# A change to a kernel

A Trainium2 kernel in Tile. Each change is traced through the code before it is run; then its result is given, and at the end why.

## The inputs

From the reference program:

~~~python
kernel_name = 'mk_prb_d2_jaxref_r4_e6f30c'
~~~

The reference program's inputs, by name, type and shape:

~~~text
L0_attn_x: float32 [8, 512, 256]
L0_attn_Wq: float32 [256, 1024]
L0_attn_bq: float32 [1024]
L0_attn_Wk: float32 [256, 1024]
L0_attn_bk: float32 [1024]
L0_attn_Wv: float32 [256, 1024]
L0_attn_bv: float32 [1024]
L0_attn_Wo: float32 [1024, 256]
L0_attn_bo: float32 [256]
L0_ffn_weight_int8: int8 [256, 256]
L0_ffn_weight_scale: float32 [256, 1]
L0_ffn_bias: float32 [256]
L1_attn_compare_left: float32 [256, 64]
L1_attn_compare_right: float32 [256, 64]
L1_attn_threshold: float32 [1]
L1_attn_gate_bias: float32 [1]
L1_ffn_W_r: float32 [256, 256]
L1_ffn_W_k: float32 [256, 256]
L1_ffn_W_v: float32 [256, 256]
L1_ffn_mu_r: float32 [256]
L1_ffn_mu_k: float32 [256]
~~~

## The kernel

This version passes the check below.

~~~python
from contextlib import ExitStack
import concourse.bass as bass
import concourse.tile as tile
from concourse import mybir
from concourse.masks import make_causal_mask, make_identity
from concourse._compat import with_exitstack
F32 = mybir.dt.float32
BF16 = mybir.dt.bfloat16
I8 = mybir.dt.int8
AF = mybir.ActivationFunctionType
ALU = mybir.AluOpType
AX = mybir.AxisListType
PSUM = bass.MemoryType.PSUM
P = 128
B, S, D = 8, 512, 256
H, L = 16, 64
NT = S // P
NK = D // P
NG = H // 4
NP = H // 2
KC = 64
WARM = 13
LN_EPS = 1e-5
Q_EPS = 1e-5
MASKED = -8e9
BIG = 3.0e38
Q = 32
NH = NP // 4
UNITS = ((15,), (14, 0), (13, 1), (12, 2), (11, 3), (10, 4), (9, 5), (8, 6), (7,))
RUNS = (UNITS[0:2], UNITS[2:4], UNITS[4:6], UNITS[6:8], UNITS[8:9])
PLACE = {i: n for n, i in enumerate(i for us in UNITS for i in us)}
BIAS = 2 * S
TURNS = BIAS + 3 * NP
ROUND = 12582912.0
@with_exitstack
def two_layers(
    ctx: ExitStack, tc, x, turns, Wq, Wk, Wv, Wo, w8, rows, sides, second, gates, out,
):
    nc = tc.nc
    const = ctx.enter_context(tc.tile_pool(name="const", bufs=1))
    big = ctx.enter_context(tc.tile_pool(name="big", bufs=2))
    small = ctx.enter_context(tc.tile_pool(name="small", bufs=8))
    xpool = ctx.enter_context(tc.tile_pool(name="xpool", bufs=1))
    far = ctx.enter_context(tc.tile_pool(name="far", bufs=1, space=bass.MemoryType.DRAM))
    ps = ctx.enter_context(tc.tile_pool(name="ps", bufs=8, space=PSUM))
    def bank(name):
        return ps.tile([P, S], F32, tag="b", name=name)
    def whole(name, columns=S):
        t = big.tile([P, NK * (S + 1)], F32, tag="big", name=name)
        return t[:, : NK * columns].rearrange("p (k n) -> p k n", k=NK)
    def tokens(b):
        return x[b].rearrange("(t p) c -> p t c", p=P)
    def output_tile(name):
        return xpool.tile([P, NT, D], F32, tag="x1", name=name, bufs=3)
    x1_far = [far.tile([P, NT * D], F32, name=f"x1f_{b}") for b in range(B)]
    xn_far = [far.tile([P, NK * S], F32, name=f"xnf_{b}") for b in range(B)]
    def load_x(b, parts=1):
        t = xpool.tile([P, NT, D], F32, tag="x", name=f"x_{b}")
        for h in range(parts):
            rows = slice(h * NT // parts, (h + 1) * NT // parts)
            nc.sync.dma_start(t[:, rows, :], tokens(b)[:, rows, :])
        return t
    cs = const.tile([P, TURNS], F32, name="cs")
    wqkv = [const.tile([P, NG, NK, 4 * L], F32, name=f"w{n}") for n in "qkv"]
    def load_group(which, g, n=1):
        nc.sync.dma_start(wqkv[which][:, g : g + n], (Wq, Wk, Wv)[which][:, g : g + n])
    x_next = [load_x(0, 2)]
    load_group(0, 0)
    load_group(1, 0)
    nc.sync.dma_start(cs, turns)
    load_group(0, 1)
    load_group(1, 1)
    load_group(2, 0, 2)
    load_group(0, 2, 2)
    load_group(1, 2, 2)
    load_group(2, 2, 2)
    ident = const.tile([P, P], F32, name="ident")
    make_identity(nc, ident)
    warm = bank("warm")
    for _ in range(WARM):
        nc.tensor.matmul(warm[:, :P], ident, ident, start=True, stop=True)
    cmask = const.tile([P, S], F32, name="cmask")
    nc.gpsimd.memset(cmask, 0.0)
    for j in range(4):
        own = cmask[j * Q : j * Q + Q, S - Q :]
        nc.gpsimd.affine_select(
            out=own, in_=own, compare_op=ALU.is_ge, fill=MASKED, base=0,
            pattern=[[-1, Q]], channel_multiplier=1,
        )
    mhalf = const.tile([P, NT], F32, name="mhalf")
    nc.gpsimd.memset(mhalf, -0.5)
    crl = const.tile([P, NK, 2 * KC], F32, name="crl")
    w2 = wqkv[1].rearrange("p g k n -> p (g k n)")[:, : 3 * NK * D].rearrange(
        "p (j k n) -> p j k n", j=3, k=NK
    )
    gs = const.tile([P, 2 * NK + 2], F32, name="gs")
    nmus = const.tile([P, 2 * NK], F32, name="nmus")
    tg = gs[:, 2 * NK :]
    w8b = const.tile([P, NK, D], BF16, name="w8b")
    rw = const.tile([P, 3, D], F32, name="rw")
    bob = rw[:, 1, :]
    xs = const.tile([P, 2], F32, name="xs")
    def load_second():
        nc.scalar.dma_start(crl, sides.rearrange("(k p) n -> p k n", p=P))
        nc.scalar.dma_start(gs, gates)
    def spread_second():
        nc.vector.tensor_scalar(crl[:, :, :KC], crl[:, :, :KC], 1.0 / D**0.5, None, ALU.mult)
        nc.vector.tensor_scalar(nmus, gs[:, : 2 * NK], -1.0, 1.0, ALU.mult, ALU.add)
    def statistics(src, name, parts=1):
        st = small.tile([P, NT, 6], F32, tag="st", name=f"st_{name}", bufs=2)
        mv = small.tile([P, NT, 2], F32, tag="mv", name=f"mv_{name}", bufs=2)
        ve = small.tile([P, NT], F32, tag="ve", name=f"ve_{name}", bufs=2)
        rstd = small.tile([P, NT], F32, tag="rstd", name=f"rstd_{name}", bufs=2)
        for h in range(parts):
            rows = slice(h * NT // parts, (h + 1) * NT // parts)
            for t in range(NT)[rows]:
                nc.vector.bn_stats(st[:, t, :], src[:, t, :])
            for t in range(NT)[rows]:
                nc.vector.bn_aggr(mv[:, t, :], st[:, t, :])
            nc.vector.tensor_scalar(ve[:, rows], mv[:, rows, 1], LN_EPS, None, ALU.add)
            nc.gpsimd.tensor_tensor(rstd[:, rows], ve[:, rows], mhalf[:, rows], ALU.pow)
        return mv, rstd
    def normalise(src, dst, stats):
        mv, rstd = stats
        for t in range(NT):
            nc.vector.tensor_scalar(
                dst[:, t, :], src[:, t, :], mv[:, t, 0:1], rstd[:, t : t + 1],
                ALU.subtract, ALU.mult,
            )
    x1s = {}
    def fetch_output(b, dst):
        x1s[b] = dst
        nc.sync.dma_start(dst.rearrange("p t n -> p (t n)"), x1_far[b])
    def fetch_input(b, r):
        nc.sync.dma_start(r.rearrange("p a n -> p (a n)"), xn_far[b])
        return r
    def quantise(b, r, xq):
        r = r.rearrange("p a n -> p (a n)")
        xq_ = xq.rearrange("p k n -> p (k n)")
        nc.vector.tensor_scalar(r, r, xs[:, 1:2], ROUND, ALU.mult, ALU.add)
        nc.vector.tensor_scalar(xq_, r, -ROUND, -128.0, ALU.add, ALU.max)
        nc.vector.tensor_scalar(xq_, xq_, 127.0, None, ALU.min)
    def add_quantised(b, half, xq, u):
        rows = slice(2 * half, 2 * half + 2)
        acc = bank(f"acc_{b}_{half}").rearrange("p (j n) -> p j n", j=2)
        for j in range(2):
            tok = bass.ts(2 * half + j, P)
            for k in range(NK):
                nc.tensor.matmul(
                    acc[:, j, :], xq[:, k, tok], w8b[:, k, :], start=(k == 0), stop=(k == NK - 1)
                )
        u = u.rearrange("p (j n) -> p j n", j=2)
        for j in range(2):
            nc.vector.scalar_tensor_tensor(
                u[:, j, :], acc[:, j, :], xs[:, 0:1], rw[:, 0, :], ALU.mult, ALU.mult
            )
        nc.gpsimd.tensor_tensor(x1s[b][:, rows, :], x1s[b][:, rows, :], u, ALU.add)
    xns, xts, mixed, lr, pcs, sums = {}, {}, {}, {}, {}, {}
    def norm(b, dst):
        xns[b] = dst
        stats = statistics(x1s[b], f"b{b}")
        return lambda: normalise(x1s[b], dst, stats)
    def turn_input(b, dst):
        nc.vector.memset(dst[:, :, 0:1], 0.0)
        for k in range(NK):
            pb = bank(f"pyt_{b}_{k}")
            for t in range(NT):
                nc.tensor.transpose(
                    pb[:, bass.ts(t, P)], xns[b][:, t, bass.ts(k, P)], ident
                )
            nc.scalar.copy(dst[:, k, 1:], pb)
        xts[b] = dst
    def sides_of(b, one, two):
        pb = bank(f"plr_{b}")
        for k in range(NK):
            nc.tensor.matmul(
                pb, crl[:, k, :], xts[b][:, k, 1:], start=(k == 0), stop=(k == NK - 1)
            )
        nc.scalar.copy(one, pb)
        nc.sync.dma_start(two[:KC, :], one[KC:, :])
        nc.sync.dma_start(two[KC:, :], one[:KC, :])
        lr[b] = one, two
    first_sides = wqkv[0].rearrange("p g k n -> p (g k n)")[:, : 2 * S].rearrange(
        "p (t s) -> p t s", t=2
    )
    with ExitStack() as c0:
        c0.enter_context(tc.manual_schedule())
        def pool(name, bufs, **kw):
            return c0.enter_context(tc.tile_pool(name=name, bufs=bufs, **kw))
        work = pool("work", 1)
        qk = pool("qk", 4)
        prob = pool("prob", 4)
        attp = pool("att", 4)
        away = pool("away", 2, space=bass.MemoryType.DRAM)
        def line(name):
            return work.tile([P, S], F32, tag="w", name=name, bufs=2)
        wo = work.tile([P, NP, D], F32, name="wo")
        rest = {}
        def load_rest():
            rest[0] = work.tile([P, NK, D // 4], mybir.dt.int32, tag="xq", name="w8i")
            for dst, src in (
                (wo, Wo.rearrange("(c p) n -> p c n", p=P)),
                (rest[0], w8.rearrange("(k p) n -> p k n", p=P)),
                (rw, rows.to_broadcast([P, 3 * D]).rearrange("p (r n) -> p r n", r=3)),
            ):
                nc.scalar.dma_start(dst, src)
        def spread_rest():
            nc.vector.tensor_copy(w8b, rest.pop(0).bitcast(I8))
            nc.gpsimd.tensor_tensor(bob, bob, rw[:, 2, :], ALU.add)
        xnT = {}
        amax = work.tile([P, B], F32, name="amax")
        normed, seen = {}, {}
        def look_at(b):
            xt = x_next.pop(0)
            seen[b] = xt, statistics(xt, f"a{b}", parts=2 if b == 0 else 1)
        def prepare(b):
            xt, stats = seen.pop(b)
            normalise(xt, xt, stats)
            normed[b] = xt
        def transpose_x(b):
            xn = normed.pop(b)
            xnT[b] = whole(f"xnT_{b}")
            for k in range(NK):
                pb = bank(f"pxt_{b}_{k}")
                for t in range(NT):
                    nc.tensor.transpose(
                        pb[:, bass.ts(t, P)], xn[:, t, bass.ts(k, P)], ident
                    )
                nc.scalar.copy(xnT[b][:, k, :], pb)
            nc.sync.dma_start(xn_far[b], xnT[b].rearrange("p k n -> p (k n)"))
            nc.vector.tensor_reduce(
                amax[:, b : b + 1], xn, AX.XY, ALU.max, apply_absolute_value=True
            )
        spread = {}
        def greatest():
            m = small.tile([P, 1], F32, tag="m", name="m", bufs=1)
            nc.vector.tensor_reduce(m, amax, AX.X, ALU.max)
            spread[0] = line("mm")[:, :P]
            nc.vector.tensor_copy(spread[0], m.to_broadcast([P, P]))
        def scale_of_x():
            pb = bank("pmax")
            nc.tensor.transpose(pb[:, :P], spread.pop(0), ident)
            g = small.tile([P, 1], F32, tag="g", name="g", bufs=1)
            nc.vector.tensor_reduce(g, pb[:, :P], AX.X, ALU.max)
            nc.vector.tensor_scalar(xs[:, 0:1], g, 1.0 / 127.0, Q_EPS, ALU.mult, ALU.max)
            nc.vector.reciprocal(xs[:, 1:2], xs[:, 0:1])
        atts = {}
        def fetch(b):
            x1s[b] = output_tile(f"x1_{b}")
            nc.sync.dma_start(x1s[b], tokens(b))
        def add_biases(b):
            for t in range(NT):
                nc.gpsimd.tensor_tensor(x1s[b][:, t, :], x1s[b][:, t, :], bob, ALU.add)
        def finish(at):
            b, g = divmod(at, NH)
            for half in range(2):
                rows = slice(2 * half, 2 * half + 2)
                pw = bank(f"pw_{at}_{half}").rearrange("p (j n) -> p j n", j=2)
                for j in range(2):
                    tok = bass.ts(2 * half + j, P)
                    for p in range(4):
                        nc.tensor.matmul(
                            pw[:, j, :], atts[at, p][:, tok], wo[:, 4 * g + p, :],
                            start=(p == 0), stop=(p == 3),
                        )
                nc.vector.tensor_tensor(x1s[b][:, rows, :], pw, x1s[b][:, rows, :], ALU.add)
            if g == NH - 1:
                nc.sync.dma_start(x1_far[b], x1s[b].rearrange("p t n -> p (t n)"))
        heads_of, vs = {}, {}
        evicted, stores = {}, {}
        def project_qk(at, which):
            b, g = divmod(at, NG)
            w = wqkv[which]
            l, y = (
                work.tile([P, 2, S], F32, tag=tag, name=f"{tag}_{at}_{which}", bufs=2) for tag in "ly"
            )
            for t in range(2):
                pb = bank(f"pq_{at}_{which}_{t}")
                for k in range(NK):
                    nc.tensor.matmul(
                        pb, w[:, g, k, bass.ts(t, P)], xnT[b][:, k, :],
                        start=(k == 0), stop=(k == NK - 1),
                    )
                bias = BIAS + which * NP + 2 * g + t
                nc.scalar.activation(l[:, t, :], pb, AF.Identity, bias=cs[:, bias : bias + 1])
            for n in range(4):
                nc.sync.dma_start(y[bass.ts(n ^ 1, Q)], l[bass.ts(n, Q)])
            evicted[at, which] = l, y
        def turn_qk(at, which):
            l, y = evicted.pop((at, which))
            h = qk.tile([P, 2, S], F32, tag=f"h{which}", name=f"h_{at}_{which}")
            for dst, src, table in ((h, l, cs[:, :S]), (y, y, cs[:, S : 2 * S])):
                nc.vector.tensor_tensor(
                    dst, src, table[:, None, :].to_broadcast([P, 2, S]), ALU.mult
                )
            nc.gpsimd.tensor_tensor(h, h, y, ALU.add)
            heads_of[at, which] = h
        def project_v(at):
            b, g = divmod(at, NH)
            stores[at] = away.tile([4, P, NT * P], F32, tag="v", name=f"va_{at}")
            for half in range(2):
                v = work.tile([P, 4, 2, P], F32, tag="v", name=f"v_{at}_{half}", bufs=2)
                for j in range(2):
                    pb = bank(f"pv_{at}_{half}_{j}")
                    for k in range(NK):
                        nc.tensor.matmul(
                            pb.rearrange("p (g n) -> p g n", g=2),
                            xnT[b][:, k, bass.ts(2 * half + j, P)],
                            wqkv[2][:, 2 * g : 2 * g + 2, k, :],
                            start=(k == 0), stop=(k == NK - 1),
                        )
                    nc.scalar.copy(v[:, :, j, :], pb.rearrange("p (r n) -> p r n", r=4))
                nc.sync.dma_start(
                    stores[at][:, :, half * 2 * P : half * 2 * P + 2 * P].rearrange("r p n -> p r n"),
                    v.rearrange("p r t n -> p r (t n)"),
                )
        def load_v(at):
            there = stores.pop(at)
            vs[at] = work.tile([P, 4, NT, P], F32, tag="vr", name=f"vr_{at}")
            for j in range(4):
                nc.sync.dma_start(
                    vs[at][j * Q : j * Q + Q].rearrange("p c t n -> p c (t n)"),
                    there[j].rearrange("(c k) n -> k c n", c=4),
                )
        scored, chances, turned, sums_of, weighed = {}, {}, {}, {}, {}
        def scores(at, run):
            for us in RUNS[run]:
                banks = [bank(f"sc_{at}_{us[0]}_{e}") for e in range(2)]
                col = 0
                for i in us:
                    n = Q * (i + 1)
                    scored[at, i] = [b[:, col : col + n] for b in banks]
                    for j in range(4):
                        q, k = (heads_of[2 * at + j // 2, which] for which in range(2))
                        for e in range(2):
                            rows = slice(e * L, e * L + L)
                            nc.tensor.matmul(
                                scored[at, i][e][j * Q : j * Q + Q, :],
                                q[rows, j % 2, bass.ts(i, Q)], k[rows, j % 2, :n],
                                start=True, stop=True,
                            )
                    col += n
        def soften(at, run):
            if at not in sums_of:
                sums_of[at] = [
                    small.tile([P, 2 * len(PLACE)], F32, tag=f"{n}16", name=f"{n}_{at}", bufs=2)
                    for n in ("nm", "sm", "rs")
                ]
            nm, sm, _ = sums_of[at]
            for us in RUNS[run]:
                p = prob.tile([P, 2, S], F32, tag="p", name=f"p_{at}_{us[0]}")
                col = 0
                for i in us:
                    n = Q * (i + 1)
                    chances[at, i] = p[:, :, col : col + n]
                    for e, sc in enumerate(scored.pop((at, i))):
                        c = 2 * PLACE[i] + e
                        nc.vector.tensor_tensor_reduce(
                            p[:, e, col : col + n], sc, cmask[:, S - n :], -1.0 / L**0.5, BIG,
                            ALU.add, ALU.min, nm[:, c : c + 1],
                        )
                        nc.scalar.activation(
                            p[:, e, col : col + n], p[:, e, col : col + n], AF.Exp,
                            bias=nm[:, c : c + 1], scale=-1.0, accum_out=sm[:, c : c + 1],
                        )
                    col += n
        def divide(at, run):
            _, sm, rs = sums_of[at]
            for us in RUNS[run]:
                first = 2 * PLACE[us[0]]
                which = slice(first, first + 2 * len(us))
                nc.vector.reciprocal(rs[:, which], sm[:, which])
                for i in us:
                    for e in range(2):
                        c = 2 * PLACE[i] + e
                        p = chances[at, i][:, e, :]
                        nc.gpsimd.tensor_scalar(p, p, rs[:, c : c + 1], 1.0, ALU.mult, ALU.mult)
        def pitch(c):
            return NT * 4 - 4 * c - 1
        def turn(at, run):
            if at not in turned:
                turned[at] = [
                    prob.tile([P, 2, 4 * pitch(c) + 1, Q], F32, tag=f"t{c}", name=f"t_{at}_{c}", bufs=1)
                    for c in range(NT)
                ]
            for i in (i for us in RUNS[run] for i in us):
                p = chances.pop((at, i))
                for c in range(i // 4 + 1):
                    n = min(4, i + 1 - 4 * c)
                    at_ = i - 4 * c
                    nc.vector.transpose(
                        turned[at][c][:, :, at_ : at_ + (n - 1) * pitch(c) + 1 : pitch(c), :],
                        p[:, :, c * P : c * P + n * Q].rearrange("p e (c n) -> p e c n", n=Q),
                    )
        def weigh(at):
            t = turned.pop(at)
            banks = [bank(f"av_{at}_{j}") for j in range(4)]
            for i in range(S // Q):
                c, m = divmod(i, 4)
                for j in range(4):
                    rows = slice(j * Q, j * Q + Q)
                    for e in range(2):
                        nc.tensor.matmul(
                            banks[j][e * L : e * L + L, i * Q :],
                            vs[at][rows, m, c, bass.ts(e, L)],
                            t[c][rows, e, m * pitch(c) + m : m * pitch(c) + NT * 4 - 4 * c, :],
                            start=(i == 0), stop=(i == S // Q - 1),
                        )
            weighed[at] = banks
        def keep_weighed(at):
            g = at % NH
            for j, av in enumerate(weighed.pop(at)):
                atts[at, j] = attp.tile([P, S], F32, tag="att", name=f"att_{at}_{j}")
                bv = BIAS + 2 * NP + 4 * g + j
                nc.scalar.activation(atts[at, j], av, AF.Identity, bias=cs[:, bv : bv + 1])
        last = B * NH - 1
        def project(at, which):
            for half in range(2):
                project_qk(2 * at + half, which)
        look_at(0)
        prepare(0)
        transpose_x(0)
        x_next.append(load_x(1))
        project_qk(0, 0)
        project_qk(0, 1)
        turn_qk(0, 0)
        project_qk(1, 0)
        turn_qk(0, 1)
        project_qk(1, 1)
        turn_qk(1, 0)
        project_v(0)
        turn_qk(1, 1)
        load_v(0)
        project_qk(2, 0)
        look_at(1)
        prepare(1)
        project_qk(2, 1)
        for at in range(last + 2):
            b, g = divmod(at, NH)
            run = at <= last
            ahead = at + 1 <= last
            late = last - 1 <= at <= last
            if g == 0 and run:
                fetch(b)
            if late:
                fetch_output(at - last + 1, output_tile(f"x1e_{at}"))
            if last - 2 <= at < last:
                xnl = fetch_input(
                    at - last + 2, xpool.tile([P, NT, D], F32, tag="x", name=f"xnl_{at}")
                )
            if run:
                scores(at, 0)
            if at >= 1:
                turn(at - 1, 4)
            if run:
                soften(at, 0)
            if at == 0:
                turn_qk(2, 0)
                load_rest()
                load_second()
            else:
                weigh(at - 1)
                keep_weighed(at - 1)
            if ahead:
                turn_qk(2 * at + 2, 1)
            if 0 < at <= last:
                load_v(at)
            if run:
                divide(at, 0)
            if at == 0:
                project_qk(3, 1)
                project_qk(3, 0)
            elif ahead:
                turn_qk(2 * at + 3, 1)
            if run:
                scores(at, 1)
                soften(at, 1)
            if at == 0:
                turn_qk(3, 1)
                turn_qk(3, 0)
            if run:
                turn(at, 0)
            if g == 1 and b + 2 < B:
                look_at(b + 2)
            if run:
                divide(at, 1)
            if 0 < at < last:
                project(at + 1, 0)
            if run:
                scores(at, 2)
                soften(at, 2)
            if 0 < at < last:
                turn_qk(2 * at + 2, 0)
            if run:
                turn(at, 1)
                divide(at, 2)
            if g == 1 and b + 2 < B:
                prepare(b + 2)
            if late:
                finish(at - 1)
            elif ahead:
                project_v(at + 1)
            if run:
                scores(at, 3)
                soften(at, 3)
            if 0 < at < last:
                turn_qk(2 * at + 3, 0)
            if run:
                turn(at, 2)
                divide(at, 3)
            if g == 0 and b + 1 < B:
                transpose_x(b + 1)
                if b + 2 < B:
                    x_next.append(load_x(b + 2))
            if at >= 1 and not late:
                finish(at - 1)
            if at == last:
                for half in range(2):
                    add_quantised(1, half, xq, line(f"u_1_{half}"))
                first_norm()
                turn_input(0, whole("yt_0", S + 1))
            if run:
                scores(at, 4)
                soften(at, 4)
                turn(at, 3)
            if at + 2 <= last:
                project(at + 2, 1)
            elif ahead:
                project_v(at + 1)
            if run:
                divide(at, 4)
            if at == 0:
                spread_rest()
                spread_second()
            if g == 0 and run:
                add_biases(b)
            if at == last - 3:
                greatest()
            elif at == last - 2:
                scale_of_x()
                xq = work.tile([P, NK, S], BF16, tag="xq", name="xq_0")
                quantise(0, xnl, xq)
            elif at == last - 1:
                for half in range(2):
                    add_quantised(0, half, xq, line(f"u_0_{half}"))
                xq = work.tile([P, NK, S], BF16, tag="xq", name="xq_1")
                quantise(1, xnl, xq)
                nc.sync.dma_start(w2, second.rearrange("j (k p) n -> p j k n", p=P))
                first_norm = norm(0, whole("yn_0").rearrange("p k (t n) -> p (k t) n", n=D))
            elif at == last:
                second_norm = norm(1, xpool.tile([P, NT, D], F32, tag="x", name="yn_1"))
                sides_of(0, first_sides[:, 0, :], first_sides[:, 1, :])
                second_norm()
    with ExitStack() as c1:
        c1.enter_context(tc.manual_schedule(engines={mybir.EngineType.PE}))
        def pool(name, bufs, **kw):
            return c1.enter_context(tc.tile_pool(name=name, bufs=bufs, **kw))
        act = pool("act", 2)
        def fetch_late(b):
            fetch_output(b, act.tile([P, NT, D], F32, tag="x1", name=f"x1l_{b}", bufs=4))
            xq = act.tile([P, NK, S], BF16, tag="xq", name=f"xq_{b}")
            quantise(b, fetch_input(b, act.tile([P, NK, S], F32, tag="xnl", name=f"xnl_{b}")), xq)
            return xq
        def complete(b, xq):
            for half in range(2):
                add_quantised(b, half, xq, act.tile([P, S], F32, tag="u", name=f"u_{b}_{half}"))
        def mix(b):
            xt, mixed[b] = xts[b], []
            for s in (1, 0):
                mx = act.tile([P, NK, S], F32, tag=f"mix{s}", name=f"mix_{b}_{s}")
                for k in range(NK):
                    nc.scalar.activation(
                        mx[:, k, :], xt[:, k, :S], AF.Copy, scale=nmus[:, s * NK + k : s * NK + k + 1]
                    )
                    nc.vector.scalar_tensor_tensor(
                        mx[:, k, :], xt[:, k, 1:], gs[:, s * NK + k : s * NK + k + 1], mx[:, k, :],
                        ALU.mult, ALU.add,
                    )
                mixed[b].append(mx)
        def compare(b):
            one, two = lr.pop(b)
            es = act.tile([P, NT, S], F32, tag="e", name=f"e_{b}")
            nm = small.tile([P, NT], F32, tag="nm4", name=f"nm4_{b}", bufs=2)
            nb = small.tile([P, NT], F32, tag="nb4", name=f"nb4_{b}", bufs=2)
            sm = small.tile([P, NT], F32, tag="sm4", name=f"sm4_{b}", bufs=2)
            rs = small.tile([P, NT], F32, tag="rs4", name=f"rs4_{b}", bufs=2)
            cs_ = [bank(f"c_{b}_{i}") for i in range(NT)]
            for i in range(NT):
                left, right = (one, two) if i % 2 == 0 else (two, one)
                rows = slice(i % 2 * KC, i % 2 * KC + KC)
                nc.tensor.matmul(
                    cs_[i], left[rows, bass.ts(i, P)], right[rows, :], start=True, stop=True
                )
            for i, c in enumerate(cs_):
                nc.vector.tensor_reduce(nm[:, i : i + 1], c, AX.X, ALU.max, negate=True)
                if i % 2:
                    two_ = slice(i - 1, i + 1)
                    nc.vector.tensor_scalar(
                        nb[:, two_], nm[:, two_], tg[:, 1:2], tg[:, 1:2], ALU.subtract, ALU.add
                    )
            for i, c in enumerate(cs_):
                e = es[:, i, :]
                nc.scalar.activation(
                    e, c, AF.Exp, bias=nb[:, i : i + 1], accum_out=sm[:, i : i + 1]
                )
                nc.vector.scalar_tensor_tensor(
                    e, c, tg[:, 0:1], e, ALU.is_gt, ALU.mult
                )
            nc.vector.reciprocal(rs, sm)
            pcs[b], sums[b] = es, rs
        def key(b):
            xk = mixed[b][0]
            kk = act.tile([P, NK, S], F32, tag="kk", name=f"kk_{b}")
            for m in range(NK):
                pb = bank(f"pk_{b}_{m}")
                for k in range(NK):
                    nc.tensor.matmul(
                        pb, w2[:, 1, k, bass.ts(m, P)], xk[:, k, :],
                        start=(k == 0), stop=(k == NK - 1),
                    )
                nc.scalar.activation(kk[:, m, :], pb, AF.Relu)
                nc.gpsimd.tensor_tensor(kk[:, m, :], kk[:, m, :], kk[:, m, :], ALU.mult)
            return kk
        def gate(b):
            xr = mixed.pop(b)[1]
            r = act.tile([P, NT, D], F32, tag="r", name=f"gate_{b}")
            for half in range(2):
                pb = bank(f"pg_{b}_{half}").rearrange("p (j n) -> p j n", j=2)
                for j in range(2):
                    for k in range(NK):
                        nc.tensor.matmul(
                            pb[:, j, :], xr[:, k, bass.ts(2 * half + j, P)], w2[:, 0, k, :],
                            start=(k == 0), stop=(k == NK - 1),
                        )
                nc.scalar.activation(r[:, 2 * half : 2 * half + 2, :], pb, AF.Sigmoid)
            return r
        def value(b, r, kk):
            x1 = x1s[b]
            for half in range(2):
                rows = slice(2 * half, 2 * half + 2)
                pb = bank(f"pvv_{b}_{half}").rearrange("p (j n) -> p j n", j=2)
                for j in range(2):
                    for k in range(NK):
                        nc.tensor.matmul(
                            pb[:, j, :], kk[:, k, bass.ts(2 * half + j, P)], w2[:, 2, k, :],
                            start=(k == 0), stop=(k == NK - 1),
                        )
                nc.vector.tensor_tensor(r[:, rows, :], pb, r[:, rows, :], ALU.mult)
                nc.gpsimd.tensor_tensor(r[:, rows, :], r[:, rows, :], x1[:, rows, :], ALU.add)
        def end(b, r):
            es, rs, xn = pcs.pop(b), sums.pop(b), xns.pop(b)
            y = act.tile([P, NT, D], F32, tag="y", name=f"y_{b}")
            pt = act.tile([P, NT, NT, P], F32, tag="ptc", name=f"ptc_{b}")
            for i in range(NT):
                tr = bank(f"trc_{b}_{i}").rearrange("p (m n) -> p m n", m=NT)
                for m in range(NT):
                    nc.tensor.transpose(tr[:, m, :], es[:, i, bass.ts(m, P)], ident)
                if i % 2 == 0:
                    nc.scalar.copy(pt[:, i], tr)
                else:
                    nc.vector.tensor_copy(pt[:, i], tr)
            each = 1 if b == B - 1 else 2
            dst = out[b].rearrange("(t p) c -> p t c", p=P)
            for at in range(0, NT, each):
                po = bank(f"po_{b}_{at}").rearrange("p (j n) -> p j n", j=2)
                for j in range(each):
                    for m in range(NT):
                        nc.tensor.matmul(
                            po[:, j, :], pt[:, at + j, m, :], xn[:, m, :],
                            start=(m == 0), stop=(m == NT - 1),
                        )
                for j in range(each):
                    i = at + j
                    nc.vector.scalar_tensor_tensor(
                        y[:, i, :], po[:, j, :], rs[:, i : i + 1], r[:, i, :],
                        ALU.mult, ALU.add,
                    )
                nc.sync.dma_start(dst[:, at : at + each, :], y[:, at : at + each, :])
        mix(0)
        xq = fetch_late(2)
        for b in range(B):
            compare(b)
            kk = key(b)
            if b + 1 < B:
                turn_input(b + 1, act.tile([P, NK, S + 1], F32, tag="xt", name=f"yt_{b + 1}"))
            r = gate(b)
            if b + 1 < B:
                sides_of(
                    b + 1, act.tile([P, S], F32, tag="lr", name=f"lr_{b + 1}"),
                    act.tile([P, S], F32, tag="rl", name=f"rl_{b + 1}"),
                )
            value(b, r, kk)
            if b + 2 < B:
                complete(b + 2, xq)
            if b + 3 < B:
                xq = fetch_late(b + 3)
            if b + 1 < B:
                mix(b + 1)
            if b + 2 < B:
                norm(b + 2, act.tile([P, NT, D], F32, tag="xn", name=f"yn_{b + 2}", bufs=3))()
            end(b, r)
def _layouts(i):
    import numpy as np
    def groups(a):
        return np.asarray(a).reshape(NK, P, NG, 4 * L).transpose(1, 2, 0, 3)
    def heads(a, n):
        return np.asarray(a).reshape(n, H, L // 2, 2).transpose(0, 1, 3, 2).reshape(n, H * L)
    def cols(a):
        return np.asarray(a).reshape(-1, P).T
    def side(names, axis):
        return np.concatenate([np.asarray(i[n]) for n in names], axis=axis)
    angle = np.arange(S, dtype=np.float32)[None, :] * (
        np.float32(1.0)
        / np.float32(10000.0) ** (np.float32(2.0) * np.arange(L // 2, dtype=np.float32) / np.float32(L))
    )[:, None]
    return {
        "x": i["L0_attn_x"],
        "turns": np.concatenate(
            [np.tile(np.cos(angle), (4, 1)),
             np.tile(np.concatenate([-np.sin(angle), np.sin(angle)]), (2, 1)),
             cols(heads(i["L0_attn_bq"], 1)), cols(heads(i["L0_attn_bk"], 1)), cols(i["L0_attn_bv"])],
            axis=1,
        ),
        "Wq": groups(heads(i["L0_attn_Wq"], D)), "Wk": groups(heads(i["L0_attn_Wk"], D)),
        "Wv": groups(i["L0_attn_Wv"]), "Wo": i["L0_attn_Wo"],
        "w8": np.ascontiguousarray(np.asarray(i["L0_ffn_weight_int8"]).T).view(np.int32),
        "rows": np.concatenate(
            [np.asarray(i[n]).reshape(1, D) for n in ("L0_ffn_weight_scale", "L0_ffn_bias", "L0_attn_bo")],
            axis=1,
        ),
        "sides": side(("L1_attn_compare_left", "L1_attn_compare_right"), 1),
        "second": np.stack([np.asarray(i[f"L1_ffn_W_{n}"]).T for n in "rkv"]),
        "gates": np.concatenate(
            [cols(i["L1_ffn_mu_r"]), cols(i["L1_ffn_mu_k"]),
             np.tile(side(("L1_attn_threshold", "L1_attn_gate_bias"), 0).reshape(1, 2), (P, 1))],
            axis=1,
        ),
    }
def kernel(**inputs):
    import numpy as np
    import concourse.bacc as bacc
    from concourse.bass_utils import run_bass_kernel_spmd
    nc = bacc.Bacc("TRN2", target_bir_lowering=False, num_devices=1)
    arrays, args = {}, []
    for name, a in _layouts(inputs).items():
        a = np.ascontiguousarray(a)
        arrays[f"in_{name}"] = a
        args.append(
            nc.dram_tensor(f"in_{name}", a.shape, mybir.dt.from_np(a.dtype), kind="ExternalInput").ap()
        )
    args.append(nc.dram_tensor("out_0", (B, S, D), F32, kind="ExternalOutput").ap())
    with tile.TileContext(nc) as tc:
        two_layers(tc, *args)
    r = run_bass_kernel_spmd(nc, [arrays], core_ids=[0])
    return r.results[0]["out_0"]
~~~

## The check

Each version is built for the chip and then run in the instruction-level simulator with its race detector on. The run must end, and the outputs must be finite and agree with the reference within bounds. A version can fail by a data race, a semaphore race, a deadlock, NaN or inf, wrong values, a read of memory that it has not written, or a refusal by the build. The simulator fills memory that was never written with NaN and refuses most reads of bytes that still belong to an earlier tile. Tile gives a tile its slot at its first write; tiles of one tag take their slots in the order in which the code first writes them, while other ready work may be reordered; a deadlock over slots is found when the kernel is built. The race detector takes semaphore waits and drains, with what follows from them, as order. Queue order serves between TensorE's matmuls and transposes, except in the row-tile case below; on another engine it does not order a compute instruction's write after an earlier compute instruction's read, whatever the distance. It also counts as data races, when nothing orders them, two engines on one PSUM bank and 32-partition quadrant, reads included; two matmuls from different row tiles of one tiling mode into one bank and quadrant; and two Pool instructions in which different Q7 cores both read or both write the same 16 partitions, the cores being counted from each operand's start partition. A wait on an engine's compute instruction covers its earlier compute instructions. Most reads of SBUF or PSUM bytes last written under another tensor's name are refused, padding included.

## Change 1, to the kernel above

~~~diff
--- before.py
+++ after.py
@@ -71,9 +71,6 @@
     load_group(0, 1)
     load_group(1, 1)
     load_group(2, 0, 2)
-    load_group(0, 2, 2)
-    load_group(1, 2, 2)
-    load_group(2, 2, 2)
     ident = const.tile([P, P], F32, name="ident")
     make_identity(nc, ident)
     warm = bank("warm")
@@ -137,9 +134,9 @@
     def quantise(b, r, xq):
         r = r.rearrange("p a n -> p (a n)")
         xq_ = xq.rearrange("p k n -> p (k n)")
-        nc.vector.tensor_scalar(r, r, xs[:, 1:2], ROUND, ALU.mult, ALU.add)
-        nc.vector.tensor_scalar(xq_, r, -ROUND, -128.0, ALU.add, ALU.max)
-        nc.vector.tensor_scalar(xq_, xq_, 127.0, None, ALU.min)
+        nc.gpsimd.tensor_scalar(r, r, xs[:, 1:2], ROUND, ALU.mult, ALU.add)
+        nc.gpsimd.tensor_scalar(xq_, r, -ROUND, -128.0, ALU.add, ALU.max)
+        nc.gpsimd.tensor_scalar(xq_, xq_, 127.0, 127.0, ALU.min, ALU.min)
     def add_quantised(b, half, xq, u):
         rows = slice(2 * half, 2 * half + 2)
         acc = bank(f"acc_{b}_{half}").rearrange("p (j n) -> p j n", j=2)
@@ -217,6 +214,9 @@
             xt, stats = seen.pop(b)
             normalise(xt, xt, stats)
             normed[b] = xt
+            nc.vector.tensor_reduce(
+                amax[:, b : b + 1], xt, AX.XY, ALU.max, apply_absolute_value=True
+            )
         def transpose_x(b):
             xn = normed.pop(b)
             xnT[b] = whole(f"xnT_{b}")
@@ -228,9 +228,6 @@
                     )
                 nc.scalar.copy(xnT[b][:, k, :], pb)
             nc.sync.dma_start(xn_far[b], xnT[b].rearrange("p k n -> p (k n)"))
-            nc.vector.tensor_reduce(
-                amax[:, b : b + 1], xn, AX.XY, ALU.max, apply_absolute_value=True
-            )
         spread = {}
         def greatest():
             m = small.tile([P, 1], F32, tag="m", name="m", bufs=1)
@@ -420,139 +417,154 @@
         look_at(0)
         prepare(0)
         transpose_x(0)
-        x_next.append(load_x(1))
         project_qk(0, 0)
         project_qk(0, 1)
         turn_qk(0, 0)
         project_qk(1, 0)
         turn_qk(0, 1)
+        x_next.append(load_x(1))
         project_qk(1, 1)
         turn_qk(1, 0)
         project_v(0)
         turn_qk(1, 1)
-        load_v(0)
-        project_qk(2, 0)
         look_at(1)
         prepare(1)
         project_qk(2, 1)
-        for at in range(last + 2):
+        for which in range(3):
+            load_group(which, 2, 2)
+        project_qk(2, 0)
+        scores(0, 0)
+        soften(0, 0)
+        turn_qk(2, 1)
+        divide(0, 0)
+        project_qk(3, 1)
+        load_v(0)
+        load_rest()
+        load_second()
+        project_qk(3, 0)
+        scores(0, 1)
+        turn_qk(2, 0)
+        soften(0, 1)
+        turn(0, 0)
+        divide(0, 1)
+        for at in range(last):
             b, g = divmod(at, NH)
-            run = at <= last
-            ahead = at + 1 <= last
-            late = last - 1 <= at <= last
-            if g == 0 and run:
-                fetch(b)
-            if late:
-                fetch_output(at - last + 1, output_tile(f"x1e_{at}"))
-            if last - 2 <= at < last:
-                xnl = fetch_input(
-                    at - last + 2, xpool.tile([P, NT, D], F32, tag="x", name=f"xnl_{at}")
-                )
-            if run:
+            two = at + 2 <= last
+            if at >= 1:
+                if g == 0:
+                    fetch(b)
+                if at in (last - 3, last - 2):
+                    s_ = at - last + 3
+                    fetch_output(s_, output_tile(f"x1e_{s_}"))
+                    xnl = fetch_input(s_, work.tile([P, NK, S], F32, tag="xnl", name=f"xnl_{s_}"))
                 scores(at, 0)
-            if at >= 1:
                 turn(at - 1, 4)
-            if run:
                 soften(at, 0)
-            if at == 0:
-                turn_qk(2, 0)
-                load_rest()
-                load_second()
-            else:
+                if at == last - 3:
+                    scale_of_x()
                 weigh(at - 1)
                 keep_weighed(at - 1)
-            if ahead:
                 turn_qk(2 * at + 2, 1)
-            if 0 < at <= last:
                 load_v(at)
-            if run:
                 divide(at, 0)
-            if at == 0:
-                project_qk(3, 1)
-                project_qk(3, 0)
-            elif ahead:
                 turn_qk(2 * at + 3, 1)
-            if run:
+                if at == last - 2:
+                    first_norm = norm(0, whole("yn_0").rearrange("p k (t n) -> p (k t) n", n=D))
                 scores(at, 1)
                 soften(at, 1)
-            if at == 0:
-                turn_qk(3, 1)
-                turn_qk(3, 0)
-            if run:
                 turn(at, 0)
             if g == 1 and b + 2 < B:
                 look_at(b + 2)
-            if run:
+            if at >= 1:
                 divide(at, 1)
-            if 0 < at < last:
                 project(at + 1, 0)
-            if run:
-                scores(at, 2)
-                soften(at, 2)
-            if 0 < at < last:
+            elif at == 0:
+                project_v(1)
+            if at in (last - 3, last - 2):
+                xq = work.tile([P, NK, S], BF16, tag="xq", name=f"xq_{s_}")
+                quantise(s_, xnl, xq)
+            if at == 0:
+                turn_qk(3, 1)
+            scores(at, 2)
+            soften(at, 2)
+            if at >= 1:
                 turn_qk(2 * at + 2, 0)
-            if run:
-                turn(at, 1)
-                divide(at, 2)
+            turn(at, 1)
+            divide(at, 2)
             if g == 1 and b + 2 < B:
                 prepare(b + 2)
-            if late:
-                finish(at - 1)
-            elif ahead:
+            if at >= 1:
                 project_v(at + 1)
-            if run:
-                scores(at, 3)
-                soften(at, 3)
-            if 0 < at < last:
-                turn_qk(2 * at + 3, 0)
-            if run:
-                turn(at, 2)
-                divide(at, 3)
-            if g == 0 and b + 1 < B:
+            else:
+                transpose_x(1)
+                x_next.append(load_x(2))
+            scores(at, 3)
+            soften(at, 3)
+            turn_qk(2 * at + 3, 0)
+            turn(at, 2)
+            divide(at, 3)
+            if g == 0 and 1 <= b < B - 1:
                 transpose_x(b + 1)
                 if b + 2 < B:
                     x_next.append(load_x(b + 2))
-            if at >= 1 and not late:
+            if at in (last - 3, last - 2):
+                for half in range(2):
+                    add_quantised(s_, half, xq, line(f"u_{s_}_{half}"))
+            if 1 <= at < last - 1:
                 finish(at - 1)
-            if at == last:
-                for half in range(2):
-                    add_quantised(1, half, xq, line(f"u_1_{half}"))
+            if at == last - 2:
                 first_norm()
-                turn_input(0, whole("yt_0", S + 1))
-            if run:
-                scores(at, 4)
-                soften(at, 4)
-                turn(at, 3)
-            if at + 2 <= last:
+            scores(at, 4)
+            soften(at, 4)
+            turn(at, 3)
+            if two:
                 project(at + 2, 1)
-            elif ahead:
-                project_v(at + 1)
-            if run:
-                divide(at, 4)
+            divide(at, 4)
             if at == 0:
                 spread_rest()
                 spread_second()
-            if g == 0 and run:
+                fetch(0)
+            if g == 0:
                 add_biases(b)
-            if at == last - 3:
+            if at == last - 4:
                 greatest()
-            elif at == last - 2:
-                scale_of_x()
-                xq = work.tile([P, NK, S], BF16, tag="xq", name="xq_0")
-                quantise(0, xnl, xq)
             elif at == last - 1:
-                for half in range(2):
-                    add_quantised(0, half, xq, line(f"u_0_{half}"))
-                xq = work.tile([P, NK, S], BF16, tag="xq", name="xq_1")
-                quantise(1, xnl, xq)
                 nc.sync.dma_start(w2, second.rearrange("j (k p) n -> p j k n", p=P))
-                first_norm = norm(0, whole("yn_0").rearrange("p k (t n) -> p (k t) n", n=D))
-            elif at == last:
-                second_norm = norm(1, xpool.tile([P, NT, D], F32, tag="x", name="yn_1"))
-                sides_of(0, first_sides[:, 0, :], first_sides[:, 1, :])
-                second_norm()
+        at = last
+        scores(at, 0)
+        soften(at, 0)
+        finish(at - 2)
+        turn(at - 1, 4)
+        scores(at, 1)
+        divide(at, 0)
+        soften(at, 1)
+        weigh(at - 1)
+        keep_weighed(at - 1)
+        load_v(at)
+        divide(at, 1)
+        scores(at, 2)
+        turn_input(0, whole("yt_0", S + 1))
+        turn(at, 0)
+        soften(at, 2)
+        turn(at, 1)
+        scores(at, 3)
+        divide(at, 2)
+        soften(at, 3)
+        scores(at, 4)
+        turn(at, 2)
+        soften(at, 4)
+        divide(at, 3)
+        finish(at - 1)
+        turn(at, 3)
+        divide(at, 4)
+        sides_of(0, first_sides[:, 0, :], first_sides[:, 1, :])
+        turn(at, 4)
+        weigh(at)
+        keep_weighed(at)
+        norm(1, xpool.tile([P, NT, D], F32, tag="x", name="yn_1"))()
+        finish(at)
     with ExitStack() as c1:
-        c1.enter_context(tc.manual_schedule(engines={mybir.EngineType.PE}))
+        c1.enter_context(tc.manual_schedule())
         def pool(name, bufs, **kw):
             return c1.enter_context(tc.tile_pool(name=name, bufs=bufs, **kw))
         act = pool("act", 2)
@@ -564,19 +576,18 @@
         def complete(b, xq):
             for half in range(2):
                 add_quantised(b, half, xq, act.tile([P, S], F32, tag="u", name=f"u_{b}_{half}"))
-        def mix(b):
-            xt, mixed[b] = xts[b], []
-            for s in (1, 0):
-                mx = act.tile([P, NK, S], F32, tag=f"mix{s}", name=f"mix_{b}_{s}")
-                for k in range(NK):
-                    nc.scalar.activation(
-                        mx[:, k, :], xt[:, k, :S], AF.Copy, scale=nmus[:, s * NK + k : s * NK + k + 1]
-                    )
-                    nc.vector.scalar_tensor_tensor(
-                        mx[:, k, :], xt[:, k, 1:], gs[:, s * NK + k : s * NK + k + 1], mx[:, k, :],
-                        ALU.mult, ALU.add,
-                    )
-                mixed[b].append(mx)
+        def mix(b, s):
+            mx = act.tile([P, NK, S], F32, tag=f"mix{s}", name=f"mix_{b}_{s}")
+            for k in range(NK):
+                nc.scalar.activation(
+                    mx[:, k, :], xts[b][:, k, :S], AF.Copy,
+                    scale=nmus[:, s * NK + k : s * NK + k + 1],
+                )
+                nc.vector.scalar_tensor_tensor(
+                    mx[:, k, :], xts[b][:, k, 1:], gs[:, s * NK + k : s * NK + k + 1], mx[:, k, :],
+                    ALU.mult, ALU.add,
+                )
+            mixed[b, s] = mx
         def compare(b):
             one, two = lr.pop(b)
             es = act.tile([P, NT, S], F32, tag="e", name=f"e_{b}")
@@ -609,7 +620,7 @@
             nc.vector.reciprocal(rs, sm)
             pcs[b], sums[b] = es, rs
         def key(b):
-            xk = mixed[b][0]
+            xk = mixed.pop((b, 1))
             kk = act.tile([P, NK, S], F32, tag="kk", name=f"kk_{b}")
             for m in range(NK):
                 pb = bank(f"pk_{b}_{m}")
@@ -622,7 +633,7 @@
                 nc.gpsimd.tensor_tensor(kk[:, m, :], kk[:, m, :], kk[:, m, :], ALU.mult)
             return kk
         def gate(b):
-            xr = mixed.pop(b)[1]
+            xr = mixed.pop((b, 0))
             r = act.tile([P, NT, D], F32, tag="r", name=f"gate_{b}")
             for half in range(2):
                 pb = bank(f"pg_{b}_{half}").rearrange("p (j n) -> p j n", j=2)
@@ -634,22 +645,19 @@
                         )
                 nc.scalar.activation(r[:, 2 * half : 2 * half + 2, :], pb, AF.Sigmoid)
             return r
-        def value(b, r, kk):
-            x1 = x1s[b]
-            for half in range(2):
-                rows = slice(2 * half, 2 * half + 2)
-                pb = bank(f"pvv_{b}_{half}").rearrange("p (j n) -> p j n", j=2)
-                for j in range(2):
-                    for k in range(NK):
-                        nc.tensor.matmul(
-                            pb[:, j, :], kk[:, k, bass.ts(2 * half + j, P)], w2[:, 2, k, :],
-                            start=(k == 0), stop=(k == NK - 1),
-                        )
-                nc.vector.tensor_tensor(r[:, rows, :], pb, r[:, rows, :], ALU.mult)
-                nc.gpsimd.tensor_tensor(r[:, rows, :], r[:, rows, :], x1[:, rows, :], ALU.add)
-        def end(b, r):
-            es, rs, xn = pcs.pop(b), sums.pop(b), xns.pop(b)
-            y = act.tile([P, NT, D], F32, tag="y", name=f"y_{b}")
+        def value(b, half, r, kk):
+            rows = slice(2 * half, 2 * half + 2)
+            pb = bank(f"pvv_{b}_{half}").rearrange("p (j n) -> p j n", j=2)
+            for j in range(2):
+                for k in range(NK):
+                    nc.tensor.matmul(
+                        pb[:, j, :], kk[:, k, bass.ts(2 * half + j, P)], w2[:, 2, k, :],
+                        start=(k == 0), stop=(k == NK - 1),
+                    )
+            nc.vector.tensor_tensor(r[:, rows, :], pb, r[:, rows, :], ALU.mult)
+            nc.gpsimd.tensor_tensor(r[:, rows, :], r[:, rows, :], x1s[b][:, rows, :], ALU.add)
+        def turn_chances(b):
+            es = pcs.pop(b)
             pt = act.tile([P, NT, NT, P], F32, tag="ptc", name=f"ptc_{b}")
             for i in range(NT):
                 tr = bank(f"trc_{b}_{i}").rearrange("p (m n) -> p m n", m=NT)
@@ -659,24 +667,31 @@
                     nc.scalar.copy(pt[:, i], tr)
                 else:
                     nc.vector.tensor_copy(pt[:, i], tr)
-            each = 1 if b == B - 1 else 2
-            dst = out[b].rearrange("(t p) c -> p t c", p=P)
-            for at in range(0, NT, each):
+            return pt
+        def end(b, ats, pt, r, y):
+            rs, xn = sums[b], xns[b]
+            for at in ats:
                 po = bank(f"po_{b}_{at}").rearrange("p (j n) -> p j n", j=2)
-                for j in range(each):
+                for j in range(2):
                     for m in range(NT):
                         nc.tensor.matmul(
                             po[:, j, :], pt[:, at + j, m, :], xn[:, m, :],
                             start=(m == 0), stop=(m == NT - 1),
                         )
-                for j in range(each):
+                for j in range(2):
                     i = at + j
                     nc.vector.scalar_tensor_tensor(
                         y[:, i, :], po[:, j, :], rs[:, i : i + 1], r[:, i, :],
                         ALU.mult, ALU.add,
                     )
-                nc.sync.dma_start(dst[:, at : at + each, :], y[:, at : at + each, :])
-        mix(0)
+                    if b == B - 1:
+                        nc.sync.dma_start(out[b].rearrange("(t p) c -> p t c", p=P)[:, i, :], y[:, i, :])
+                if b < B - 1:
+                    nc.sync.dma_start(
+                        out[b].rearrange("(t p) c -> p t c", p=P)[:, at : at + 2, :], y[:, at : at + 2, :]
+                    )
+        mix(0, 1)
+        mix(0, 0)
         xq = fetch_late(2)
         for b in range(B):
             compare(b)
@@ -689,16 +704,23 @@
                     b + 1, act.tile([P, S], F32, tag="lr", name=f"lr_{b + 1}"),
                     act.tile([P, S], F32, tag="rl", name=f"rl_{b + 1}"),
                 )
-            value(b, r, kk)
+                mix(b + 1, 1)
+            value(b, 0, r, kk)
+            if b + 1 < B:
+                mix(b + 1, 0)
+            value(b, 1, r, kk)
+            pt = turn_chances(b)
             if b + 2 < B:
                 complete(b + 2, xq)
+            y = act.tile([P, NT, D], F32, tag="y", name=f"y_{b}")
+            end(b, (0,), pt, r, y)
+            if b + 2 < B:
+                normal = norm(b + 2, act.tile([P, NT, D], F32, tag="xn", name=f"yn_{b + 2}", bufs=3))
             if b + 3 < B:
                 xq = fetch_late(b + 3)
-            if b + 1 < B:
-                mix(b + 1)
+            end(b, (2,), pt, r, y)
             if b + 2 < B:
-                norm(b + 2, act.tile([P, NT, D], F32, tag="xn", name=f"yn_{b + 2}", bufs=3))()
-            end(b, r)
+                normal()
 def _layouts(i):
     import numpy as np
     def groups(a):
~~~

### Trace

Step 1. The diff, in order.
- The loads of groups 2 and 3 of `wqkv` leave the head of the kernel and return after `project_qk(2, 1)`.
- `quantise` moves from Vector to Pool, on `r`, `xq_` and `xs`.
- The `amax` reduce moves from `transpose_x` to `prepare`.
- The preamble takes over parts of turn 0: `scores(0, 0)`, `scores(0, 1)`, their softening, and projections 2 and 3.
- The loop becomes `range(last)`, with turn `last` unrolled after it. `fetch_output`, `quantise`, `add_quantised`, `norm(0)`, `greatest` and `scale_of_x` come earlier. `xnl` becomes a new tag in `work`.
- `finish` gets new conditions, and `fetch(0)` moves to the end of turn 0.
- The second context schedules every engine manually. `mix`, `value` and `end` are split. Tags there: `mix0`, `mix1`, `y`, `ptc`, `xn`, all as before.

Step 2. Weight loads. The first reader of group 2 is `project_qk(2, 0)` or `project_qk(2, 1)`; `at` 2 gives `divmod(2, 4)` = batch 0, group 2. `project_qk(2, 1)` is written before `for which in range(3): load_group(which, 2, 2)`. It reads `wqkv[1][:, 2]`, which no earlier line writes now: the loads before it are groups 0 and 1 of q and k, and groups 0 and 1 of v. Is this a read of unwritten memory? Correspondence: `load_group(1, 0)` and `load_group(1, 1)` carry n=1, so groups 0 and 1 only. The project in question uses `w[:, g, k, ...]` with `g` from `divmod(at, NG)`, and NG is `H // 4` = 4, so g = 2. The first write of `wqkv[1][:, 2:4]` is therefore later in program order than its first read. Tile derives its waits from the order of the code, so the matmul has no wait on that load, and the load has to wait for the matmul as a write after a read. The matmul would read bytes never written, which the simulator fills with NaN. This is a finding, kept for the ranking.

Step 3. Pool `tensor_scalar`. All operands are SBUF: `r` fp32, `xq_` bf16, the scalar `xs[:, 1:2]`. The Trainium skill bars Pool from PSUM, and none is touched. The three instructions work on whole 128-partition tiles, so each Q7 core reads its own 16 partitions. Values match: a second `min` with 127.0 changes nothing. This closes.

Step 4. `amax`. `prepare(7)` runs at `at` = 11 (b = 5, g = 1, b + 2 = 7). `greatest()` runs at `last - 4` = 11, after it; `last` = 8·2 − 1 = 15. `scale_of_x()` runs at 12. All eight columns exist before the read.

Step 5. Space in the first context grows by `xnl`, 2·512·4 = 4096 bytes. The sum per partition:
- const 36576, big 8256, small about 1472, xpool 16384;
- work: w 4096, wo 8192, xq 2048, amax 32, l and y 16384, v 8192, vr 8192, xnl 4096 = 51232;
- qk 32768, prob 16384 + 37888 = 54272, att 8192.

The total is 209152 bytes against about 208 KiB, so about 3,700 bytes remain. It fits.

Step 6. Tags `l` and `y`, two slots each. In the preamble, `project_qk(3, 0)` is written while `l_2_0` and `l_3_1` are live, and `turn_qk(2, 0)` comes after it. Is that a cycle? The `l_3_0` write is on ScalarE and waits for Vector's read of `l_2_0`. Before that read, Vector has only `soften(0, 0)`, `turn_qk(2, 1)` and `divide(0, 0)`, and the shift into `y_2_0` sits earlier on the sync queue. Nothing there waits for `l_3_0`. No cycle arises.

Step 7. Tag `x1`, three slots (`bufs=3` in `output_tile`). Lives by turn:
- At 12: `fetch(6)` takes a slot, then `x1e_0`. `x1_5` is live until `finish(11)` in this turn. Three are held.
- At 13: `x1e_1` takes the slot of `x1_5`. Held: `x1_6`, `x1e_0`, `x1e_1`. `finish(12)` runs, with g = 0, so nothing is stored.
- At 14: g = 0, so `fetch(7)` asks for a slot. `x1e_0` and `x1e_1` stay live into the second context, where `value` reads `x1s[b][:, rows, :]` for b = 0 and 1. `x1_6` is released only by `finish(13)`, whose `nc.sync.dma_start(x1_far[b], ...)` is its last reader.

Where is `finish(13)`? The loop has `if 1 <= at < last - 1:`, so at 14 it does not run. It is `finish(at - 2)` in the unrolled tail, after turn 14.

Step 8. Does engine order leave a way out, as in step 6? `fetch(7)` is a DMA on `nc.sync`, waiting for the store of `x1_6`. That store is on the same sync queue, behind `fetch(7)`, and the region is under `manual_schedule()`, which keeps the written order. So the DMA waits for a DMA behind itself. A second route closes the same way: the shifts into `y` for `project(15, 0)` are behind `fetch(7)`, `turn_qk(30, 0)` needs them, `scores(15, 0)` needs those heads, and `finish(13)` follows it on TensorE. The old code ran `finish(13)` at 14 and fetched batch 1's output only at 15. The cycle is certain.

Step 9. Correction check on step 2: the order of the new lines is `look_at(1)`, `prepare(1)`, `project_qk(2, 1)`, then the `load_group` loop, then `project_qk(2, 0)`. The finding stands as to order of code. It shows when the kernel runs.

Step 10. Remaining places. Tag `x`: `load_x(1)` follows all readers of `x_0`. Tag `big`: `yn_0` is first written at 13, after `project_v(13)` at 12 ended the use of `xnT_6`. In the second context `end` reads `sums[b]` and `xns[b]`, both set earlier. The tags there keep their sizes.

Step 11. Weighing. Two faults stand: the read of group 2 of the k weights before its load, seen only in a run, and the slot cycle on `x1`, which Tile finds while building. The build comes first, so the forecast is a deadlock over the `x1` slots at `fetch(7)`, with the unwritten weights hidden behind it.

Verdict before the run: it deadlocks (chance of passing: 2 in 100).

### Result

The version deadlocked.

~~~text
DeadlockException: Deadlock detected!
Tile x1_7_8451 (needed by I-8452, InstDMACopy from kernel.py::247) is waiting for a slot of tag 'x1' of pool 'xpool' (bufs=3); all of that tag's slots are held by x1_6_7223, x1e_0_7225, x1e_1_7841.
If the tiles on a line above must be live at the same time, raise bufs= for their tag or give some of them another tag.
  line 774, in kernel: with tile.TileContext(nc) as tc:
~~~

## Trying a fix

Steps 7 and 8 found this: x1_7 is the tile of `fetch(7)` at turn 14, and the holders are x1_6, x1e_0 and x1e_1, against bufs=3. `finish(13)` moved behind that fetch. Step 2's early read of group 2 by `project_qk(2, 1)` is mended too.

~~~diff
--- before.py
+++ after.py
@@ -430,7 +430,7 @@
         look_at(1)
         prepare(1)
-        project_qk(2, 1)
         for which in range(3):
             load_group(which, 2, 2)
+        project_qk(2, 1)
         project_qk(2, 0)
         scores(0, 0)
@@ -452,5 +452,5 @@
             two = at + 2 <= last
             if at >= 1:
-                if g == 0:
+                if g == 0 and two:
                     fetch(b)
                 if at in (last - 3, last - 2):
@@ -525,5 +525,5 @@
                 spread_second()
                 fetch(0)
-            if g == 0:
+            if g == 0 and two:
                 add_biases(b)
             if at == last - 4:
@@ -535,4 +535,6 @@
         soften(at, 0)
         finish(at - 2)
+        fetch(B - 1)
+        add_biases(B - 1)
         turn(at - 1, 4)
         scores(at, 1)
~~~

`fetch(7)` now follows `finish(13)` and its store, so x1_6 gives up its slot with three tiles still enough; `add_biases(7)` still precedes `finish(14)`. The weight loads precede their first reader. No tile is added, so the space total stays. The remaining risk is a fault hidden behind the build error in the unrolled turn 15 or in the fully manual second context, whose slot orders otherwise recount cleanly. Chance of passing: 85 in 100.

The patched version passed the check.

The pass confirms both mends together; neither hunk was run alone, and the patched version was not run on a chip. The cause says "`finish(13)` moved behind that fetch", but it already followed `fetch(7)` within turn 14 before the change. New are the earlier `fetch_output` calls. The patch cures the slot cycle. It gives up batch 7's fetch during turn 14. By the code, `add_biases(B - 1)` could instead follow `divide(at, 2)` and still precede `finish(14)`, so that Pool's work for `divide(at, 0)` to `divide(at, 2)` need not wait for it.

## Why change 1 failed

The rule comes from the message and the code: when all slots of a tag are held, a new tile gets one only once a holder's last use is done. `manual_schedule()` keeps each engine's written order, so that use must not depend on work that waits behind the request.

Before the change, turn 14 also began with `fetch(7)`, ahead of `finish(13)`. It was safe because batch 0's output was fetched only after it in turn 14, and batch 1's in turn 15, once `finish(13)` had been written. Three tiles were enough.

On a chip. The build stops while the instructions are being ordered, so no program exists and nothing reaches a chip.

The trace in hindsight. Steps 7 and 8 decided it and hold: the holders are those listed there. Step 1 has a small slip: `project_qk(2, 0)` and `project_qk(2, 1)` already stood before the loop, so of the projections only `project_qk(3, 1)` and `project_qk(3, 0)` came out of turn 0.

The message also bears out step 6: the build got past the early `l` slots to turn 14.

The second fault, found in step 2, was never run. By the code, `project_qk(2, 1)` read `wqkv[1][:, 2]` before `load_group(1, 2, 2)` was written. A failure there is likely but unshown, since the patched version places the loads before that projection.

To carry over. When first writes of a tag's tiles are moved to earlier turns, or last uses to later ones, list the live tiles turn by turn against `bufs`. Where all slots are held at a request, check also that the release it needs does not wait, on its own queue or through another engine, for work behind that request.
